# Attention and MoE kernel: new SBUF homes for early x tiles and the normalised staging rows, a later softmax-normalisation schedule, a new logit order and rate, and gate-row sums moved into the hidden phase

A Trainium2 kernel in raw Bass for eight cores, reviewed for correctness before it was run.

## The reference

~~~python
import numpy as np
import jax
import jax.numpy as jnp
def _softmax(x, axis=-1):
    return jax.nn.softmax(x, axis=axis)
def _gelu(x):
    return jax.nn.gelu(x, approximate=True)
def _silu(x):
    return jax.nn.silu(x)
def _sigmoid(x):
    return jax.nn.sigmoid(x)
def _layernorm(x, axis=-1, eps=1e-5):
    m = jnp.mean(x, axis=axis, keepdims=True)
    v = jnp.var(x, axis=axis, keepdims=True)
    return (x - m) / jnp.sqrt(v + eps)
def _scatter_add(tgt, idx, src, axis=0):
    return tgt.at[idx].add(src)
def _segment_sum(src, seg, n):
    return jax.ops.segment_sum(src, seg, n)
kernel_name = 'mk_prb_d1_jaxref_1024_b3e958'
def setup_inputs(seed: int = 0):
    np.random.seed(seed)
    _w = jnp.asarray
    def _L0_attn_setup():
        import jax, jax.numpy as jnp
        import numpy as np
        EMBED_DIM = 1024
        NUM_HEADS = 16
        HEAD_DIM = EMBED_DIM // NUM_HEADS
        key = jax.random.key(seed)
        k1, k2, k3 = jax.random.split(key, 3)
        B, S, E = (2, 2048, EMBED_DIM)
        x = jax.random.normal(k1, (B, S, E), dtype=jnp.float32)
        w_qkv = jax.random.normal(k2, (3 * E, E), dtype=jnp.float32) * (1.0 / np.sqrt(E))
        w_out = jax.random.normal(k3, (E, E), dtype=jnp.float32) * (1.0 / np.sqrt(E))
        return {'x': x, 'w_qkv': w_qkv, 'w_out': w_out}
    _L0_attn_in = _L0_attn_setup()
    def _L0_ffn_setup():
        import jax, jax.numpy as jnp
        import numpy as np
        B, S, D, H, E, K = (4, 2048, 1024, 4096, 4, 2)
        key = jax.random.key(seed)
        ks = jax.random.split(key, 7)
        s1 = 1.0 / np.sqrt(D)
        s2 = 1.0 / np.sqrt(H)
        return {'x': jax.random.normal(ks[0], (B, S, D), jnp.float32), 'w1': jax.random.uniform(ks[1], (E, D, H), jnp.float32, -s1, s1), 'b1': jax.random.uniform(ks[2], (E, H), jnp.float32, -s1, s1), 'w2': jax.random.uniform(ks[3], (E, H, D), jnp.float32, -s2, s2), 'b2': jax.random.uniform(ks[4], (E, D), jnp.float32, -s2, s2), 'wr': jax.random.uniform(ks[5], (D, E), jnp.float32, -s1, s1), 'br': jax.random.uniform(ks[6], (E,), jnp.float32, -s1, s1)}
    _L0_ffn_in = _L0_ffn_setup()
    _d = {
        "L0_attn_x": _L0_attn_in["x"],
        "L0_attn_w_qkv": _L0_attn_in["w_qkv"],
        "L0_attn_w_out": _L0_attn_in["w_out"],
        "L0_ffn_w1": _L0_ffn_in["w1"],
        "L0_ffn_b1": _L0_ffn_in["b1"],
        "L0_ffn_w2": _L0_ffn_in["w2"],
        "L0_ffn_b2": _L0_ffn_in["b2"],
        "L0_ffn_wr": _L0_ffn_in["wr"],
        "L0_ffn_br": _L0_ffn_in["br"],
    }
    _x0 = _d["L0_attn_x"]
    _d["L0_attn_x"] = jax.random.normal(jax.random.fold_in(jax.random.key(seed), 1), (8, 2048, 1024), dtype=_x0.dtype)
    del _x0
    return _d
def reference(L0_attn_x, L0_attn_w_qkv, L0_attn_w_out, L0_ffn_w1, L0_ffn_b1, L0_ffn_w2, L0_ffn_b2, L0_ffn_wr, L0_ffn_br):
    def _L0_attn_ref(x, w_qkv, w_out):
        import jax, jax.numpy as jnp
        import numpy as np
        EMBED_DIM = 1024
        NUM_HEADS = 16
        HEAD_DIM = EMBED_DIM // NUM_HEADS
        B, S, E = x.shape
        H, D = (NUM_HEADS, HEAD_DIM)
        qkv = jnp.einsum('bse,fe->bsf', x, w_qkv)
        qkv = qkv.reshape(B, S, 3, H, D).transpose(2, 0, 3, 1, 4)
        q, k, v = (qkv[0], qkv[1], qkv[2])
        scale = 1.0 / jnp.sqrt(jnp.asarray(D, dtype=x.dtype))
        scores = jnp.einsum('bhqd,bhkd->bhqk', q, k) * scale
        causal = jnp.tril(jnp.ones((S, S), dtype=bool))
        scores = jnp.where(causal, scores, jnp.asarray(-1e+30, dtype=scores.dtype))
        attn = jax.nn.softmax(scores, axis=-1)
        out = jnp.einsum('bhqk,bhkd->bhqd', attn, v)
        out = out.transpose(0, 2, 1, 3).reshape(B, S, E)
        return jnp.einsum('bse,fe->bsf', out, w_out)
    def _L0_ffn_ref(x, w1, b1, w2, b2, wr, br):
        import jax, jax.numpy as jnp
        import numpy as np
        B, S, D, H, E, K = (4, 2048, 1024, 4096, 4, 2)
        Bx, Sx, Dx = x.shape
        xf = x.reshape(-1, Dx)
        logits = xf @ wr + br
        topk_vals, topk_idx = jax.lax.top_k(logits, K)
        gates = jax.nn.softmax(topk_vals, axis=-1)
        h = jax.nn.gelu(jnp.einsum('nd,edh->enh', xf, w1) + b1[:, None, :], approximate=False)
        y = jnp.einsum('enh,ehd->end', h, w2) + b2[:, None, :]
        c = jnp.einsum('eh,ehd->ed', jax.nn.gelu(b1, approximate=False), w2) + b2
        c_sum = c.sum(axis=0)
        yt = jnp.transpose(y, (1, 0, 2))
        y_sel = jnp.take_along_axis(yt, topk_idx[:, :, None], axis=1)
        c_sel = c[topk_idx]
        out = jnp.einsum('nk,nkd->nd', gates, y_sel - c_sel + c_sum[None, None, :])
        return out.reshape(Bx, Sx, Dx)
    x = L0_attn_x
    xn = _layernorm(x, axis=-1)
    x = x + _L0_attn_ref(xn, L0_attn_w_qkv, L0_attn_w_out) + _L0_ffn_ref(xn, L0_ffn_w1, L0_ffn_b1, L0_ffn_w2, L0_ffn_b2, L0_ffn_wr, L0_ffn_br)
    return x
~~~

## The kernel before

This version passed the check below.

Parts that the change does not touch are left out, as marked.

~~~python
import contextlib
import numpy as np
import concourse.bass as bass
import concourse.mybir as mybir
from concourse.bass_utils import run_bass_kernel_spmd
F32 = mybir.dt.float32
BF16 = mybir.dt.bfloat16
I32 = mybir.dt.int32
AF = mybir.ActivationFunctionType
ALU = mybir.AluOpType
AX = mybir.AxisListType
S = 2048
D = 1024
NE = 4
HID = 4096
NTS = 16
NDC = 8
NPAIR = 8
PITCH = 1152
FULL = 1024
CAP = 1088
ENGINES = ("sync", "gpsimd", "tensor", "vector", "scalar")
class _Plan:
    def __init__(self):
        self.blocks = [{e: [] for e in ENGINES}]
        self.conds = {}
    def brk(self, cond=None):
        self.blocks.append({e: [] for e in ENGINES})
        if cond is not None:
# ... lines 30 to 63 left out
def build_nc():
    nc = bass.Bass("TRN2", target_bir_lowering=False)
    x_h = nc.dram_tensor("x", [S, D], F32, kind="ExternalInput")
    wqk_h = nc.dram_tensor("wqk", [NPAIR, 128, 2048], F32, kind="ExternalInput")
    wv_h = nc.dram_tensor("wv", [2, 128, 4096], F32, kind="ExternalInput")
    wo_h = nc.dram_tensor("wo", [128, 8192], F32, kind="ExternalInput")
    w1_h = nc.dram_tensor("w1", [NE, D, HID], F32, kind="ExternalInput")
    b1_h = nc.dram_tensor("b1", [NE, HID], F32, kind="ExternalInput")
    w2_h = nc.dram_tensor("w2", [NE, HID, D], F32, kind="ExternalInput")
    b2_h = nc.dram_tensor("b2", [NE, D], F32, kind="ExternalInput")
    wr_h = nc.dram_tensor("wrt", [NE, D], F32, kind="ExternalInput")
    br_h = nc.dram_tensor("br", [NE], F32, kind="ExternalInput")
    y_h = nc.dram_tensor("y", [S, D], F32, kind="ExternalOutput")
    xn_h = nc.dram_tensor("xn_tm", [S, D], BF16, kind="Internal")
# ... lines 78 to 146 left out
    SMALL = 14080
    assert top[0] <= SMALL, top[0]
    o_xn, o_v, o_g, o_qk = SMALL, SMALL + 32768, SMALL + 65536, SMALL + 81920
    o_p = o_qk + 16384
    o_cat = o_p + 24576
    o_wv = o_cat + 32768
    o_wp = o_wv + 16384
    o_xg = o_wp + 8192
    xn_fm = at("xn_fm", [128, NDC * S], BF16, o_xn)
    v_sb = at("v_sb", [128, NTS * NPAIR * 192], BF16, o_v)
    q_sb = [at(f"q{i}", [128, S], BF16, o_qk + 8192 * i) for i in range(2)]
    k_sb = [at(f"k{i}", [128, S], BF16, o_qk + 4096 + 8192 * i) for i in range(2)]
    p_sb = [at(f"p{i}", [128, 1024], BF16, o_p + 2048 * i) for i in range(3)]
    rcp = at("rcp", [128, 512], F32, o_p + 6144)
    usb = [at(f"usb{i}", [128, 1024], F32, o) for i, o in enumerate((o_wv, o_p + 16384, o_qk, o_qk + 12288))]
    coefT = at("coefT", [128, S], BF16, o_p + 20480)
    cat = at("cat", [128, NPAIR * S], BF16, o_cat)
    wv = [at(f"wv{i}", [128, 4096], BF16, o_wv + 8192 * i) for i in range(2)]
    wo = at("wo_sb", [128, 8192], BF16, o_wv)
    wp = [at(f"wp{i}", [128, 2048], BF16, o_wp + 4096 * i) for i in range(2)]
    wr_bc = at("wr_bc", [128, 4096], F32, o_xg)
    junk = at("junk", [128, 1024], BF16, o_xg + 16384)
    ohB = at("ohB", [128, 64 * 80], BF16, o_xg)
    ohA = [at(f"ohA{i}", [128, 2048], BF16, o_xg + 10240 + 4096 * i) for i in range(2)]
    xt_off = [o_wv + 8192 + 4096 * t for t in range(2)] + [o_p + 4096 * t for t in range(6)] + \
        [o_cat + 4096 * t for t in range(8)]
    xt = [at(f"xt{t}", [128, 2048], F32, xt_off[t]) if t % 2 == 0 else None for t in range(NTS)]
    xr = [at(f"xr{i}", [128, 1024], F32, o) for i, o in
          enumerate((o_wp, o_wp + 4096, o_p + 16384))]
    w1b = [at(f"w1b{i}", [128, 4096], BF16, o_xn + 8192 * i) for i in range(4)]
    h_sb = at("h_sb", [128, 16 * PITCH], BF16, o_v)
    gacc = at("gacc", [128, 1024], F32, o_v + 36864)
    c8 = at("c8", [8, 1024], F32, o_p + 16384)
    cst = at("cst", [128, 1024], BF16, o_wp + 6144)
    dst4 = [at(f"dst{i}", [128, 1024], F32, o_cat + 36864 + 4096 * i) for i in range(4)]
    gw = at("gw", [128, 4096], BF16, o_v + 40960)
    w2b = [at(f"w2b{i}", [128, 4096], BF16, o_qk + 8192 * i) for i in range(4)]
    yacc = at("yacc", [128, 9 * 1024], F32, o_cat)
    xg = at("xg", [128, 8 * PITCH], BF16, o_xg)
    xstA = [at(f"xstA{i}", [128, 1024], BF16, o_p + 8192 + 2048 * i) for i in range(4)]
    xstB = [at(f"xstB{i}", [128, 1024], BF16, o_cat + 36864 + 2048 * i) for i in range(9)]
    assert o_xg + 18432 <= nc.sbuf_top - base, (o_xg + 18432, nc.sbuf_top - base)
    def xtile(ts):
        return xt[ts - ts % 2][:, (ts % 2) * 1024:(ts % 2 + 1) * 1024]
    P01 = nc.alloc_psum_tensor("P01", [128, 1024], F32)
    P23 = nc.alloc_psum_tensor("P23", [128, 1024], F32)
    P45 = nc.alloc_psum_tensor("P45", [128, 1024], F32)
    P67 = nc.alloc_psum_tensor("P67", [128, 1024], F32)
    SB = [P01, P23]
    FB = [P67[:, 0:512], P67[:, 512:1024]]
    ctx = contextlib.ExitStack()
    names = ["SX", "SWR", "SWO", "SWRB", "SB2", "ST", "SV", "SS", "SG", "SXT", "SGW"]
    for pre, n in (("SXD", 8), ("SWV", 2), ("SWQ", 2), ("SXR", 3), ("SY", 3), ("SA", 2),
                   ("SGA", 9), ("SWA", 4), ("SWB", 4), ("SCD", 4), ("SAH", 4), ("SAL", 2), ("SXN", 4)):
        names += [f"{pre}{i}" for i in range(n)]
    sem = {n: ctx.enter_context(nc.semaphore(n)) for n in names}
    C = {n: 0 for n in sem}
    P = _Plan()
# ... lines 205 to 293 left out
    mv3 = mv[:].rearrange("p (t c) -> p t c", c=2)
    def group(key, pre, mms, evict):
        def gen():
            b = bank_i[0] % 2
# ... lines 298 to 310 left out
    def qk_group(hp, tt, isq, eng="vector"):
# ... lines 312 to 314 left out
        def pre():
            return [(f"SWQ{hp % 2}", v_wq[hp])] + [xn_ev[ts] for ts in range(tt * 4, tt * 4 + 4)]
        mms = [lambda t, bank, dc=dc: t.matmul(
            bank, w[:, dc * 256 + o:dc * 256 + o + 128],
            xn_fm[:, dc * S + tt * 512:dc * S + (tt + 1) * 512],
            start=(dc == 0), stop=(dc == NDC - 1)) for dc in range(NDC)]
        def evict(bank, v):
            W("vector", "ST", v)
            if hp == 1 and tt == 0:
# ... lines 324 to 326 left out
            return ("SV", e)
        return group(("q" if isq else "k", hp, tt), pre, mms, evict)
    def v_group(half, ts, on_act):
        def pre():
            return [(f"SWV{half}", 16), xn_ev[ts]]
        mms = [lambda t, bank, dc=dc: t.matmul(
            bank, xn_fm[:, dc * S + ts * 128:dc * S + (ts + 1) * 128],
            wv[half][:, dc * 512:(dc + 1) * 512],
            start=(dc == 0), stop=(dc == NDC - 1)) for dc in range(NDC)]
        def evict(bank, v):
            dst = bass.AP(v_sb, (ts * NPAIR + half * 4) * 192,
                          [[NTS * NPAIR * 192, 128], [192, 4], [128, 2], [1, 64]])
            src = bank.rearrange("p (g h c) -> p g h c", g=4, h=2)
            if on_act:
                W("scalar", "ST", v)
                r = ("SS", I("scalar", "SS", lambda s: s.activation(dst, src, AF.Identity)))
            else:
                W("vector", "ST", v)
                r = ("SV", I("vector", "SV", lambda d: d.tensor_copy(dst, src)))
            v_ev[(half, ts)] = r
            return r
        return group(("v", half, ts), pre, mms, evict)
    def run_all(g):
        for _ in g:
            pass
    def logit(ts, k, half):
        if (ts, k, half) == (2, 0, 0):
            W("vector", "SWRB", v_wr)
            W("vector", "SWR", C["SWR"])
            W("vector", "SG", v_c2)
        if half == 0:
            E("vector", lambda v: v.drain())
        E("vector", lambda v: v.scalar_tensor_tensor(
            junk[:, half * 512:(half + 1) * 512], xtile(ts)[:, half * 512:(half + 1) * 512], mv[:, 2 * ts:2 * ts + 1],
            wr_bc[:, k * 1024 + half * 512:k * 1024 + (half + 1) * 512],
            ALU.subtract, ALU.mult,
            accum_out=lraw[:, half * 64 + ts * 4 + k:half * 64 + ts * 4 + k + 1]))
    xnb = [at(f"xnb{i}", [128, 1024], BF16, o_qk + 8192 + 2048 * i) for i in range(4)]
    def norm_stats(j):
        W("vector", f"SXD{j}", 16)
        for ts in (2 * j, 2 * j + 1):
            for h in range(2):
                E("vector", lambda v, ts=ts, h=h: v.bn_stats(
                    bst[:, (ts % 4) * 12 + h * 6:(ts % 4) * 12 + h * 6 + 6],
                    xtile(ts)[:, h * 512:(h + 1) * 512]))
        E("vector", lambda v: v.drain())
        v_mv = 0
        for ts in (2 * j, 2 * j + 1):
            v_mv = I("vector", "SV", lambda v, ts=ts: v.bn_aggr(
                mv[:, 2 * ts:2 * ts + 2],
# ... lines 377 to 391 left out
    def norm_rows(ts, v_nm):
        W("scalar", "SS", v_nm)
        if ts >= 4:
            W("scalar", "ST", v_tr[ts - 4])
            W("scalar", f"SXN{ts % 4}", C[f"SXN{ts % 4}"])
        v_xn[ts] = I("scalar", "SS", lambda s: s.activation(
            xnb[ts % 4][:], xtile(ts), AF.Identity, bias=nmr_a[:, ts:ts + 1], scale=r_a[:, ts:ts + 1]))
        W("gpsimd", "SS", v_xn[ts])
        I("gpsimd", f"SXN{ts % 4}", lambda e: e.dma_start(
            xn_h.ap()[ts * 128:(ts + 1) * 128, :], xnb[ts % 4][:]), 16)
    def transpose_in(ts):
        tb = SB[ts % 2]
        W("tensor", "SS", v_xn[ts])
        W("tensor", *trg[ts % 2])
        for dc in range(NDC):
            fn = (lambda t, dc=dc: t.matmul(
                tb[:, dc * 128:(dc + 1) * 128], xnb[ts % 4][:, dc * 128:(dc + 1) * 128],
                identb[:], start=True, stop=True))
            if dc < NDC - 1:
                E("tensor", fn)
            else:
                v_tr[ts] = I("tensor", "ST", fn)
    def transpose_out(ts):
        eng = "vector" if ts % 2 == 0 else "scalar"
        W(eng, "ST", v_tr[ts])
        dst = bass.AP(xn_fm, ts * 128, [[NDC * S, 128], [S, NDC], [1, 128]])
        src = SB[ts % 2][:].rearrange("p (c t) -> p c t", t=128)
        if ts % 2 == 0:
            xn_ev[ts] = ("SV", I("vector", "SV", lambda v: v.tensor_copy(dst, src)))
        else:
            xn_ev[ts] = ("SS", I("scalar", "SS", lambda s: s.activation(dst, src, AF.Identity)))
        trg[ts % 2] = xn_ev[ts]
    first_logits = [(ts, k, half) for ts in (2, 3, 8) for k in range(NE) for half in range(2)]
    v_nm = norm_stats(0)
    for j in range(9):
        if j >= 1:
            transpose_out(2 * j - 2)
            transpose_out(2 * j - 1)
        if j < 8:
            norm_rows(2 * j, v_nm)
            norm_rows(2 * j + 1, v_nm)
            if j == 6:
                load_wqk(1)
        if j < 7:
            v_nm = norm_stats(j + 1)
        for _ in range((0, 0, 0, 0, 0, 4, 6, 6, 4)[j]):
            logit(*first_logits.pop(0))
        if 2 <= j < 8:
            for ts in (2 * j - 4, 2 * j - 3):
                run_all(v_group(0, ts, True))
            if j % 2 == 1 and j < 7:
                run_all(qk_group(0, (j - 3) // 2, False))
                run_all(qk_group(0, (j - 3) // 2, True))
        if j < 8:
            transpose_in(2 * j)
            transpose_in(2 * j + 1)
    v_b1c = bias_columns()
    steps = [(hp, qt, kb) for hp in range(NPAIR) for qt in range(4) for kb in range(4 * qt + 3)]
    n_st = len(steps)
    v_qk, v_exp, v_msk, v_av = {}, {}, {}, {}
    v_mult = {}
    last_u = [("SS", v_b1c)] * 2
    u_read = [("SG", C["SG"])]
    pend, later = [], []
    W("scalar", "SV", C["SV"])
    W("scalar", "SG", v_c2)
    W("tensor", "SG", v_c2)
    W("vector", "SG", v_c2)
    for b in range(4):
        W("vector", f"SXN{b}", C[f"SXN{b}"])
    def geom(i):
        hp, qt, kb = steps[i]
        jd = max(kb - 4 * qt, 0)
        blocks = [(kb, 128 * jd, 512 - 128 * jd, 0)]
        if jd == 2:
            blocks.append((kb + 1, 384, 128, 256))
        return hp, qt, kb, blocks, blocks[-1][2] + blocks[-1][3]
    def need(key):
        while key not in done:
            fill(1)
    def emit_qk(i):
        hp, qt, kb, blocks, n = geom(i)
        need(("k", hp, kb // 4))
        need(("q", hp, qt))
        sb = SB[i % 2]
        if i >= 2:
# ... lines 478 to 482 left out
        if kb == 0:
            W("tensor", *q_ev[(hp, qt)])
        for kk, qo, m, o in blocks:
            for h in range(2):
                fn = (lambda t, h=h, kk=kk, qo=qo, m=m, o=o: t.matmul(
                    sb[:, h * 512 + o:h * 512 + o + m],
                    k_sb[hp % 2][h * 64:h * 64 + 64, kk * 128:(kk + 1) * 128],
                    q_sb[hp % 2][h * 64:h * 64 + 64, qt * 512 + qo:(qt + 1) * 512],
                    start=True, stop=True))
                if h == 1 and kk == blocks[-1][0]:
                    v_qk[i] = I("tensor", "ST", fn)
                else:
                    E("tensor", fn)
    def emit_exp(i):
        hp, qt, kb, blocks, n = geom(i)
        W("scalar", "ST", v_qk[i])
        if i >= 3:
# ... lines 500 to 510 left out
    def emit_av(i):
        hp, qt, kb, blocks, n = geom(i)
        if i in v_msk:
            W("tensor", "SV", v_msk[i])
# ... lines 515 to 517 left out
        for kk, qo, m, o in blocks:
            need(("v", half, kk))
            W("tensor", *v_ev[(half, kk)])
        sp = kb == 4 * qt + 2
        p = p_sb[i % 3]
        for h in range(2):
            if kb == 0:
                W("tensor", *last_u[h])
            for kk, qo, m, o in blocks:
                c = (kk * NPAIR + hp) * 192 + h * 64
                fn = (lambda t, h=h, kk=kk, qo=qo, m=m, o=o, c=c: t.matmul(
                    P45[:, h * 512 + qo:(h + 1) * 512], v_sb[:, c:c + 128],
                    p[:, h * 512 + o:h * 512 + o + m], start=(kk == 0), stop=(kk == 4 * qt + 3)))
                if h == 1 and kk == blocks[-1][0]:
                    v_av[i] = I("tensor", "ST", fn)
                else:
                    E("tensor", fn)
        if sp:
            u = usb[3 if hp == 0 and qt < 2 else 0 if hp < 4 else 1 if hp < NPAIR - 1 else 2]
            W("vector", "ST", v_av[i])
            W("vector", *u_read[0])
            for h in range(2):
                last_u[h] = ("SV", I("vector", "SV", lambda v, h=h: v.tensor_copy(
                    u[:, h * 512:(h + 1) * 512], P45[:, h * 512:(h + 1) * 512])))
            pend.append(lambda: normalise(hp, qt, u, last_u[1]))
    def normalise(hp, qt, u, copied):
        W("scalar", *copied)
        W("scalar", *u_read[0])
        E("scalar", lambda s: s.activation(rcp[0:64, :], u[64:128, 0:512], AF.Ln))
        v_ln = I("scalar", "SS", lambda s: s.activation(rcp[64:128, :], u[0:64, 512:1024], AF.Ln))
        W("scalar", "SS", v_ln)
        v_rx = I("scalar", "SS", lambda s: s.activation(rcp[:], rcp[:], AF.Exp, scale=cneg1[:, 0:1]))
        eng, s = ("gpsimd", "SG") if hp < 3 else ("vector", "SV")
        def times():
            W(eng, "SS", v_rx)
            W(eng, *copied)
            for h in range(2):
                r = slice(h * 64, h * 64 + 64)
                v_mult[(hp, qt)] = (s, I(eng, s, lambda e, r=r, h=h: e.tensor_tensor(
                    cat[r, hp * S + qt * 512:hp * S + (qt + 1) * 512],
                    u[r, h * 512:(h + 1) * 512], rcp[r, :], ALU.mult)))
            u_read[0] = v_mult[(hp, qt)]
        later.append(times)
    fq = []
    popped = [0]
    def fill(n):
        while n > 0 and fq:
            try:
                next(fq[0])
                popped[0] += 1
                n -= 1
            except StopIteration:
                fq.pop(0)
        assert n <= 0 or not fq
    dveq = []
    dveq += [lambda a=a: logit(*a) for a in first_logits]
    for ts in (0, 1, 9, 10, 11, 12, 13, 14, 15, 6, 7, 4, 5):
        for k in range(NE):
            for half in range(2):
                dveq.append(lambda ts=ts, k=k, half=half: logit(ts, k, half))
        if ts == 1:
            dveq.append(lambda: values_2())
    def values_2():
        E("vector", lambda v: v.drain())
        W("gpsimd", "SV", I("vector", "SV", lambda v: v.memset(cnt[:, 0:1], 0.0)))
        load_wv(1)
    lgt3 = lgt[:].rearrange("p (t k) -> p t k", k=4)
    rt = {}
    def r_logits():
# ... lines 587 to 714 left out
    def oh_group(e_):
        def pre():
            return [("SV", rt[("low", e_)])]
        mms = [lambda t, bank, ts=ts: t.matmul(
            bank[:, 0:80], ohA[e_ % 2][:, ts * 128:(ts + 1) * 128],
            ohB[:, (ts * 4 + e_) * 80:(ts * 4 + e_ + 1) * 80],
            start=(ts == 0), stop=(ts == 15)) for ts in range(16)]
        def evict(bank, v):
            v_oh[e_] = v
            W("vector", "ST", v)
# ... lines 725 to 778 left out
    def o_group(ts, half):
        def pre():
            return [("SWO", 16), v_mult[(NPAIR - 1, ts // 4)]]
        mms = [lambda t, bank, ec=ec: t.matmul(
            bank, cat[:, ec * S + ts * 128:ec * S + (ts + 1) * 128],
            wo[:, ec * 1024 + half * 512:ec * 1024 + (half + 1) * 512],
            start=(ec == 0), stop=(ec == NDC - 1)) for ec in range(NDC)]
        def evict(bank, v):
            if half == 0:
                W("vector", f"SXR{ts % 3}", v_xr[ts])
# ... lines 789 to 809 left out
    def gather(q, t, buf, free=0):
        W("gpsimd", "SXT", free)
        W("gpsimd", *u_read[0])
        return I("gpsimd", f"SGA{t}", lambda g: g.indirect_dma_start(
            buf[:], None, xn_h.ap(), bass.IndirectOffsetOnAxis(idx_sb[:, q:q + 1], 0)), 16)
    def transpose_rows(t, buf, v_ga):
        W("sync", f"SGA{t}", v_ga)
        C["SXT"] += 16
# ... lines 818 to 821 left out
    for hp in range(NPAIR - 1):
# ... lines 823 to 828 left out
        if hp == 0:
            late = []
            for ts in range(12, 16):
                late.append(v_group(0, ts, False))
            a = [qk_group(0, 2, False), qk_group(0, 2, True)] + late + \
                [qk_group(0, 3, False), qk_group(0, 3, True)] + a
        pair_fill[hp] = [(x, 8) for x in a]
    def cost(i):
        hp, qt, kb, blocks, n = geom(i)
        return 0.14 + 2 * n * 0.00095 + (2.0 if kb == 0 else 0.0)
    emit_qk(0)
    emit_qk(1)
    emit_exp(0)
    dacc = 0.0
    first_rows = list(range(9))
    o_early = [[0, 1], [2, 3], [4]]
    for i in range(n_st):
        hp, qt, kb = steps[i]
        if qt == 0 and kb == 0:
            while fq and hp > 0:
                fill(1)
            fq.extend(g for g, _ in pair_fill[hp])
# ... lines 851 to 853 left out
            if hp == NPAIR - 1:
                W("gpsimd", "ST", C["ST"])
        if hp < NPAIR - 2 and kb == 0 and qt == (0 if hp else 3):
            assert ("k", hp, 3) in done and ("q", hp, 3) in done
            W("gpsimd", "ST", C["ST"])
            load_wqk(hp + 2)
        if hp == 4 and qt == 0 and kb == 2:
            W("gpsimd", "ST", C["ST"])
            W("gpsimd", *u_read[0])
            I("gpsimd", "SWO", lambda g: g.dma_start(wo[:], wo_h.ap()), 16)
        if i + 2 < n_st:
            emit_qk(i + 2)
        if i + 1 < n_st:
            emit_exp(i + 1)
        while later:
            later.pop(0)()
        while pend:
            pend.pop(0)()
        cum += cost(i)
        if hp < NPAIR - 1:
            fill(max(0, int(round(tot * min(1.0, cum / (0.92 * csum_)))) - popped[0]))
        else:
            fill(3 if kb else 10)
        if hp == NPAIR - 1 and qt and kb == 3:
            fq.extend(o_group(ts, half) for ts in o_early[qt - 1] for half in range(2))
        dacc += 2.0 if i < 2 else 0.78 if hp < 4 else 0.72
        while dacc >= 1.0:
            dacc -= 1.0
            if dveq:
                dveq.pop(0)()
        emit_av(i)
        last = kb == 4 * qt + 2
        if hp == 5 and qt == 3 and kb == 8:
            assert not dveq and ("oh", NE - 1) in done
            for eng in ENGINES:
                if eng != "vector":
                    W(eng, "SV", rt["idx"])
                E(eng, lambda e, eng=eng: ne_reg.__setitem__(
                    eng, [e.value_load(t) for t in [nei[0:1, k:k + 1] for k in range(NE)] + [nmxi[0:1, 0:1]]]))
            W("gpsimd", "SV", rt["idx"])
            for b in range(4):
                W("gpsimd", f"SXN{b}", C[f"SXN{b}"])
        if hp == 6 and kb == 0 and qt != 1 and first_rows:
            W("gpsimd", "SXT", C["SXT"])
            W("gpsimd", "ST", v_av[i])
            for t in first_rows[:4]:
                transpose_rows(t, xstA[t % 4], gather(t, t, xstA[t % 4]))
            del first_rows[:4]
        if hp == NPAIR - 1 and last:
            if qt == 0:
                W("sync", "ST", C["ST"])
                W("sync", "SV", C["SV"])
                W("sync", *v_mult[(NPAIR - 2, 3)])
                for ts in range(3):
                    load_xr(ts)
                emit_w1(0, 0)
                emit_w1(0, 1)
    xgv[0] = C["SXT"]
    pend.pop(0)()
    later.pop(0)()
    while fq:
        fill(1)
    o_late = [ts for ts in range(NTS) if ts > o_early[2][-1]]
    W("gpsimd", "ST", C["ST"])
    W("gpsimd", *last_u[1])
    emit_w1(0, 2)
    emit_w1(0, 3)
    for g_ in guard + last_u:
        W("tensor", *g_)
    DENSE = [(6, hc) for hc in (5, 9, 13)] + [(7, hc) for hc in (0, 2, 4, 6, 8, 11)]
    PH = [P45[:, 0:512], P45[:, 512:1024], P67[:, 0:512], P67[:, 512:1024]]
    PY = [P01, P23]
    WIDE = ([(t * 128, 128) for t in (0, 1, 2, 3)] + [(FULL, 64)] + [(t * 128, 128) for t in (4, 5, 6, 7)],
            [(0, 363), (363, 363), (726, 362)])
    EVEN = ([(t * 128, 128) for t in range(8)], [(0, 512), (512, 512)])
    def ffn(slot0, ntiles, first):
        state = {"h": 0, "y": 0, "a": 0, "c": 0, "gw": 0, "gwn": 0, "ts": 0}
        geluv, evict, auxev, hblk, ylast, gel = {}, {}, {}, {}, {}, {}
        def tile_q(e_, t):
            return e_ * 16 + slot0 // 128 + t
        def gathers(e_):
            return {t: gather(tile_q(e_, t), t, xstB[t], C["SXT"]) for t in range(ntiles)}
        def transposes(e_, v_ga):
            for t in range(ntiles):
                transpose_rows(t, xstB[t], v_ga[t])
            xgv[e_] = C["SXT"]
        def scatter(e_, t, v_st, part=0):
# ... lines 941 to 944 left out
            if part:
                r = slice(64 * part - 64, 64 * part)
                I("gpsimd", f"SAH{e_}", lambda g: g.indirect_dma_start(
                    y_h.ap(), bass.IndirectOffsetOnAxis(idx_sb[0:64, e_ * 16 + 8:e_ * 16 + 9], 0),
                    yacc[r, t * 1024:(t + 1) * 1024], None, compute_op=ALU.add), 16)
                return
            if t == 0 and e_ == 3:
# ... lines 952 to 957 left out
        def emit_h(step, cols):
            e_, u = divmod(step, 2)
            if first and step == 0:
                E("scalar", lambda s: s.activation(hfake[:], b1_sb[:], AF.Gelu))
            if u == 0:
                W("tensor", "SXT", xgv[e_])
            for hc in range(16):
# ... lines 965 to 968 left out
                for o, n in cols:
                    i = state["h"]
                    state["h"] += 1
                    bank = PH[i % 4]
                    if i - 4 in geluv:
# ... lines 974 to 980 left out
                        if dc == NDC - 1:
                            v_g = I("tensor", "ST", fn)
                        else:
                            E("tensor", fn)
                    W("scalar", "ST", v_g)
                    col = e_ * 32 + u * 16 + hc
                    geluv[i] = I("scalar", "SS", lambda s, hc=hc, o=o, n=n, bank=bank, col=col: s.activation(
                        h_sb[:, hc * PITCH + o:hc * PITCH + o + n],
                        bank[:, 0:n], AF.Gelu, bias=b1_sb[:, col:col + 1]))
                    gel[(step, hc)] = geluv[i]
                if hc % 4 == 3:
                    hblk[(step, b)] = v_g
                if first and 1 <= step < 4 and hc == 8:
                    load_gw()
                if first and (step, hc) in DENSE:
                    dense()
                if first and step == 0 and o_late:
                    o_tile(o_late.pop(0))
                if first and step == 0 and hc % 4 == 1:
                    W("gpsimd", "ST", v_g)
                    W("gpsimd", *u_read[0])
                    emit_w2(0, hc // 4)
                    if hc == 13:
                        load_gw()
        def py_next():
            i = state["y"]
            if i - 2 in evict:
                W("tensor", "SV", evict[i - 2])
            state["y"] += 1
            return i, PY[i % 2]
        def aux_next():
            i = state["a"]
            if i - 2 in auxev:
                W("tensor", "SV", auxev[i - 2])
            state["a"] += 1
            return i, (P45, P67)[i % 2]
        def g_rows(mms, add=False):
            i, pt = aux_next()
            v_g = 0
            for half in range(2):
                for k, (grp, col, rhs, o, st, sp) in enumerate(mms):
                    fn = (lambda t, grp=grp, col=col, rhs=rhs, o=o, st=st, sp=sp, half=half: t.matmul(
                        pt[32 * grp:32 * grp + 32, half * 512:(half + 1) * 512],
                        bass.AP(hfake, col, [[128, 128], [0, 32]]),
                        rhs[:, o + half * 512:o + (half + 1) * 512], start=st, stop=sp))
                    if half == 1 and k == len(mms) - 1:
                        v_g = I("tensor", "ST", fn)
                    else:
                        E("tensor", fn)
            W("vector", "ST", v_g)
            if add:
                E("vector", lambda v: v.drain())
                auxev[i] = I("vector", "SV", lambda v: v.tensor_tensor(gacc[:], pt[:], gacc[:], ALU.add))
            else:
                auxev[i] = I("vector", "SV", lambda v: v.tensor_copy(gacc[:], pt[:]))
            return v_g
        def g_sum(e_, v_gacc):
            i, pt = aux_next()
            W("tensor", "SV", v_gacc)
            v_g = 0
            for half in range(2):
                v_g = I("tensor", "ST", lambda t, half=half: t.matmul(
                    pt[0:8, half * 512:(half + 1) * 512], sel[:, e_ * 8:e_ * 8 + 8],
                    gacc[:, half * 512:(half + 1) * 512], start=True, stop=True))
            W("vector", "ST", v_g)
            if not state["c"]:
                W("vector", "SB2", 16)
            state["c"] = 1
            E("vector", lambda v: v.drain())
            auxev[i] = I("vector", "SV", lambda v: v.tensor_tensor(c8[:], pt[0:8, :], c8[:], ALU.add))
        def o_tile(ts):
            i, pt = py_next()
            W("tensor", *v_mult[(NPAIR - 1, ts // 4)])
            v_o = 0
            for ec in range(NDC):
                for half in range(2):
                    fn = (lambda t, ec=ec, half=half: t.matmul(
                        pt[:, half * 512:(half + 1) * 512],
                        cat[:, ec * S + ts * 128:ec * S + (ts + 1) * 128],
                        wo[:, ec * 1024 + half * 512:ec * 1024 + (half + 1) * 512],
                        start=(ec == 0), stop=(ec == NDC - 1)))
                    if ec == NDC - 1 and half == 1:
# ... lines 1063 to 1066 left out
            W("vector", "ST", v_o)
            evict[i] = I("vector", "SV", lambda v: v.tensor_tensor(
                xr[ts % 3][:], pt[:], xr[ts % 3][:], ALU.add))
            store_y(ts, evict[i])
        def c_init():
            for b in range(3):
                W("vector", f"SY{b}", C[f"SY{b}"])
            E("vector", lambda v: v.memset(cst[:], 0.0))
            v_c8 = I("vector", "SV", lambda v: v.memset(c8[:], 0.0))
            W("sync", "SV", v_c8)
            I("sync", "SB2", lambda e: e.dma_start(c8[4:8, :], b2_h.ap()), 16)
            for b in range(3):
                W("gpsimd", f"SY{b}", C[f"SY{b}"])
        def load_gw():
            c = state["gwn"]
            if c == 8:
                return
            state["gwn"] += 1
            W("gpsimd", "ST", state["gw"])
            state["gwv"] = I("gpsimd", "SGW", lambda g: g.dma_start(
                gw[:].rearrange("p (hc d) -> p hc d", d=1024),
                w2_h.ap()[NE - 1, c * 512:(c + 1) * 512, :]
                .rearrange("(hc p) d -> p hc d", p=128)), 16)
        def c_final():
# ... lines 1091 to 1094 left out
            W("vector", "SXT", C["SXT"])
        def dense(aux=False):
            ts = state["ts"]
            state["ts"] += 1
# ... lines 1099 to 1115 left out
        def last_tile(t):
            i, pt = py_next()
            q = tile_q(NE - 1, t)
            for half in range(2):
                c = slice(half * 512, (half + 1) * 512)
                v_y = 0
                for hc in range(16):
                    fn = (lambda tt, hc=hc, c=c: tt.matmul(
                        pt[:, c], h_sb[:, hc * PITCH + t * 128:hc * PITCH + t * 128 + 128],
                        w2b[hc // 4][:, (hc % 4) * 1024 + c.start:(hc % 4) * 1024 + c.stop],
                        start=(hc == 0), stop=(hc == 15)))
# ... lines 1127 to 1131 left out
                yc = yacc[:, t * 1024 + half * 512:t * 1024 + (half + 1) * 512]
                evict[i] = I("vector", "SV", lambda v, c=c, yc=yc: v.scalar_tensor_tensor(
                    yc, pt[:, c], gate_sb[:, q:q + 1], yc, ALU.mult, ALU.add))
                W("gpsimd", "SV", evict[i])
                I("gpsimd", f"SAL{half}", lambda g, half=half, yc=yc: g.indirect_dma_start(
                    y_h.ap().rearrange("s (h c) -> (s h) c", h=2),
                    bass.IndirectOffsetOnAxis(idx2[:, half:half + 1], 0), yc, None, compute_op=ALU.add), 16)
        def emit_y(step, tiles):
            e_, u = divmod(step, 2)
            v_ga = 0
            last = len(tiles) - 1
            if first and step == 0:
                c_init()
            for p, (off, rows) in enumerate(tiles):
                t = off // 128
                if p == 1:
                    W("tensor", "SS", geluv[state["h"] - 1])
                if first and step < 6 and p == 1:
                    g_rows([(b, e_ * 32 + u * 16 + 4 * b + j, w2b[b], j * 1024, j == 0, j == 3)
                            for j in range(4) for b in range(4)])
                    v_ga = C["SV"]
                if first and step < 4 and p in (3, last - 1):
                    W("tensor", "SGW", state["gwv"])
                    state["gw"] = g_rows([(j, 3 * 32 + (2 * step + (p > 4)) * 4 + j, gw, j * 1024, True, True)
                                          for j in range(4)], add=(p > 4))
                    v_ga = C["SV"]
                    if p == 3:
                        load_gw()
                if first and (step < 6 and p == 2 or step < 4 and p == last):
                    g_sum(e_ if p == 2 else NE - 1, v_ga)
                if first and step == 6 and 0 < p < 8:
                    dense(True)
                if first and step == 7 and p == last:
                    last_tile(t)
                    break
                i, pt = py_next()
                v_y = 0
                for hc in range(16):
                    b = hc // 4
                    if p == 0:
                        W("tensor", "SS", gel[(step, hc)])
                        if hc % 4 == 0:
# ... lines 1174 to 1176 left out
                    for half in range(2):
                        for k in ((hc,) if rows == 128 else (hc - 1, hc)):
                            r = 0 if rows == 128 else 64 * (k % 2)
                            fn = (lambda tt, b=b, k=k, off=off, rows=rows, r=r, half=half, pt=pt: tt.matmul(
                                pt[r:r + rows, half * 512:(half + 1) * 512],
                                h_sb[:, k * PITCH + off:k * PITCH + off + rows],
                                w2b[b][:, (k % 4) * 1024 + half * 512:(k % 4) * 1024 + (half + 1) * 512],
# ... lines 1184 to 1191 left out
                if u == 0:
                    if p == 0:
                        W("vector", "SA0", C["SA0"])
                        W("vector", "SA1", C["SA1"])
                    evict[i] = I("vector", "SV", lambda v, t=t, gate=gate, pt=pt: v.tensor_scalar_mul(
                        yacc[:, t * 1024:(t + 1) * 1024], pt[:], gate))
                else:
# ... lines 1199 to 1228 left out
        def either(e_):
# ... lines 1230 to 1243 left out
            for s in C:
# ... lines 1245 to 1247 left out
                for arm, c in zip(arms, counts):
                    if c[s] < C[s]:
                        eng = {"ST": "tensor", "SS": "scalar", "SV": "vector"}[s]
                        arm[eng].append(lambda e, s=s, n=C[s] - c[s]: e.drain().then_inc(sem[s], n))
            P.choose(lambda eng: ne_reg[eng][e_] > FULL, arms)
            state["h"] = state["y"] = state["a"] = 0
# ... lines 1254 to 1296 left out
_CACHE = {}
# ... lines 1298 to 1324 left out
~~~

## The change

The change places x tiles 2 and 3 in the second q/k buffer and the `xnb` staging rows in the p/rcp area, so that fewer logits must finish before attention starts. Each normalisation is issued two steps after its last AV matmul and its multiply three steps after, so that scalar, vector and gpsimd do not stall on one another. Tile 2's logits move to the head of `dveq`, whose rate rises to 0.84. In the FFN, the gate-row products of the last expert move from `emit_y` into `emit_h`, where they use the P01/P23 banks.

~~~diff
--- before.py
+++ after.py
@@ -167,9 +167,10 @@
     wr_bc = at("wr_bc", [128, 4096], F32, o_xg)
     junk = at("junk", [128, 1024], BF16, o_xg + 16384)
     ohB = at("ohB", [128, 64 * 80], BF16, o_xg)
     ohA = [at(f"ohA{i}", [128, 2048], BF16, o_xg + 10240 + 4096 * i) for i in range(2)]
-    xt_off = [o_wv + 8192 + 4096 * t for t in range(2)] + [o_p + 4096 * t for t in range(6)] + \
+    xt_off = [o_wv + 8192 + 4096 * t for t in range(2)] + [o_qk + 8192 + 4096 * t for t in range(2)] + \
+        [o_p + 4096 * t for t in range(2, 6)] + \
         [o_cat + 4096 * t for t in range(8)]
     xt = [at(f"xt{t}", [128, 2048], F32, xt_off[t]) if t % 2 == 0 else None for t in range(NTS)]
     xr = [at(f"xr{i}", [128, 1024], F32, o) for i, o in
           enumerate((o_wp, o_wp + 4096, o_p + 16384))]
@@ -349,9 +350,9 @@
     def run_all(g):
         for _ in g:
             pass
     def logit(ts, k, half):
-        if (ts, k, half) == (2, 0, 0):
+        if (ts, k, half) == (3, 0, 0):
             W("vector", "SWRB", v_wr)
             W("vector", "SWR", C["SWR"])
             W("vector", "SG", v_c2)
         if half == 0:
@@ -360,9 +361,9 @@
             junk[:, half * 512:(half + 1) * 512], xtile(ts)[:, half * 512:(half + 1) * 512], mv[:, 2 * ts:2 * ts + 1],
             wr_bc[:, k * 1024 + half * 512:k * 1024 + (half + 1) * 512],
             ALU.subtract, ALU.mult,
             accum_out=lraw[:, half * 64 + ts * 4 + k:half * 64 + ts * 4 + k + 1]))
-    xnb = [at(f"xnb{i}", [128, 1024], BF16, o_qk + 8192 + 2048 * i) for i in range(4)]
+    xnb = [at(f"xnb{i}", [128, 1024], BF16, o_p + 2048 * i) for i in range(4)]
     def norm_stats(j):
         W("vector", f"SXD{j}", 16)
         for ts in (2 * j, 2 * j + 1):
             for h in range(2):
@@ -420,9 +421,9 @@
             xn_ev[ts] = ("SV", I("vector", "SV", lambda v: v.tensor_copy(dst, src)))
         else:
             xn_ev[ts] = ("SS", I("scalar", "SS", lambda s: s.activation(dst, src, AF.Identity)))
         trg[ts % 2] = xn_ev[ts]
-    first_logits = [(ts, k, half) for ts in (2, 3, 8) for k in range(NE) for half in range(2)]
+    first_logits = [(ts, k, half) for ts in (3, 8) for k in range(NE) for half in range(2)]
     v_nm = norm_stats(0)
     for j in range(9):
         if j >= 1:
             transpose_out(2 * j - 2)
@@ -433,9 +434,9 @@
             if j == 6:
                 load_wqk(1)
         if j < 7:
             v_nm = norm_stats(j + 1)
-        for _ in range((0, 0, 0, 0, 0, 4, 6, 6, 4)[j]):
+        for _ in range((0, 0, 0, 0, 0, 3, 3, 3, 3)[j]):
             logit(*first_logits.pop(0))
         if 2 <= j < 8:
             for ts in (2 * j - 4, 2 * j - 3):
                 run_all(v_group(0, ts, True))
@@ -457,9 +458,9 @@
     W("scalar", "SG", v_c2)
     W("tensor", "SG", v_c2)
     W("vector", "SG", v_c2)
     for b in range(4):
-        W("vector", f"SXN{b}", C[f"SXN{b}"])
+        W("scalar", f"SXN{b}", C[f"SXN{b}"])
     def geom(i):
         hp, qt, kb = steps[i]
         jd = max(kb - 4 * qt, 0)
         blocks = [(kb, 128 * jd, 512 - 128 * jd, 0)]
@@ -538,10 +539,11 @@
             W("vector", *u_read[0])
             for h in range(2):
                 last_u[h] = ("SV", I("vector", "SV", lambda v, h=h: v.tensor_copy(
                     u[:, h * 512:(h + 1) * 512], P45[:, h * 512:(h + 1) * 512])))
-            pend.append(lambda: normalise(hp, qt, u, last_u[1]))
-    def normalise(hp, qt, u, copied):
+            copied = last_u[1]
+            pend.append((i + 2, lambda: normalise(i + 3, hp, qt, u, copied)))
+    def normalise(then, hp, qt, u, copied):
         W("scalar", *copied)
         W("scalar", *u_read[0])
         E("scalar", lambda s: s.activation(rcp[0:64, :], u[64:128, 0:512], AF.Ln))
         v_ln = I("scalar", "SS", lambda s: s.activation(rcp[64:128, :], u[0:64, 512:1024], AF.Ln))
@@ -556,9 +558,9 @@
                 v_mult[(hp, qt)] = (s, I(eng, s, lambda e, r=r, h=h: e.tensor_tensor(
                     cat[r, hp * S + qt * 512:hp * S + (qt + 1) * 512],
                     u[r, h * 512:(h + 1) * 512], rcp[r, :], ALU.mult)))
             u_read[0] = v_mult[(hp, qt)]
-        later.append(times)
+        later.append((then, times))
     fq = []
     popped = [0]
     def fill(n):
         while n > 0 and fq:
@@ -570,9 +572,9 @@
                 fq.pop(0)
         assert n <= 0 or not fq
     dveq = []
     dveq += [lambda a=a: logit(*a) for a in first_logits]
-    for ts in (0, 1, 9, 10, 11, 12, 13, 14, 15, 6, 7, 4, 5):
+    for ts in (2, 0, 1, 9, 10, 11, 12, 13, 14, 15, 6, 7, 4, 5):
         for k in range(NE):
             for half in range(2):
                 dveq.append(lambda ts=ts, k=k, half=half: logit(ts, k, half))
         if ts == 1:
@@ -864,20 +866,20 @@
         if i + 2 < n_st:
             emit_qk(i + 2)
         if i + 1 < n_st:
             emit_exp(i + 1)
-        while later:
-            later.pop(0)()
-        while pend:
-            pend.pop(0)()
+        if later and later[0][0] == i:
+            later.pop(0)[1]()
+        if pend and pend[0][0] == i:
+            pend.pop(0)[1]()
         cum += cost(i)
         if hp < NPAIR - 1:
             fill(max(0, int(round(tot * min(1.0, cum / (0.92 * csum_)))) - popped[0]))
         else:
             fill(3 if kb else 10)
         if hp == NPAIR - 1 and qt and kb == 3:
             fq.extend(o_group(ts, half) for ts in o_early[qt - 1] for half in range(2))
-        dacc += 2.0 if i < 2 else 0.78 if hp < 4 else 0.72
+        dacc += 2.0 if i < 2 else 0.84 if hp < 4 else 0.72
         while dacc >= 1.0:
             dacc -= 1.0
             if dveq:
                 dveq.pop(0)()
@@ -908,10 +910,10 @@
                     load_xr(ts)
                 emit_w1(0, 0)
                 emit_w1(0, 1)
     xgv[0] = C["SXT"]
-    pend.pop(0)()
-    later.pop(0)()
+    pend.pop(0)[1]()
+    later.pop(0)[1]()
     while fq:
         fill(1)
     o_late = [ts for ts in range(NTS) if ts > o_early[2][-1]]
     W("gpsimd", "ST", C["ST"])
@@ -989,10 +991,16 @@
                         bank[:, 0:n], AF.Gelu, bias=b1_sb[:, col:col + 1]))
                     gel[(step, hc)] = geluv[i]
                 if hc % 4 == 3:
                     hblk[(step, b)] = v_g
-                if first and 1 <= step < 4 and hc == 8:
+                if first and 1 <= step < 5 and hc in (2, 13):
+                    W("tensor", "SGW", state["gwv"])
+                    k = 2 * step - 2 + (hc == 13)
+                    state["gw"] = g_rows([(j, 3 * 32 + k * 4 + j, gw, j * 1024, True, True)
+                                          for j in range(4)], py_next, evict, hc == 13)
                     load_gw()
+                if first and 1 <= step < 5 and hc == 14:
+                    g_sum(NE - 1, C["SV"], py_next, evict)
                 if first and (step, hc) in DENSE:
                     dense()
                 if first and step == 0 and o_late:
                     o_tile(o_late.pop(0))
@@ -1013,10 +1021,11 @@
             if i - 2 in auxev:
                 W("tensor", "SV", auxev[i - 2])
             state["a"] += 1
             return i, (P45, P67)[i % 2]
-        def g_rows(mms, add=False):
-            i, pt = aux_next()
+        def g_rows(mms, nxt=None, ev=None, add=False):
+            i, pt = (nxt or aux_next)()
+            ev = auxev if ev is None else ev
             v_g = 0
             for half in range(2):
                 for k, (grp, col, rhs, o, st, sp) in enumerate(mms):
                     fn = (lambda t, grp=grp, col=col, rhs=rhs, o=o, st=st, sp=sp, half=half: t.matmul(
@@ -1029,14 +1038,15 @@
                         E("tensor", fn)
             W("vector", "ST", v_g)
             if add:
                 E("vector", lambda v: v.drain())
-                auxev[i] = I("vector", "SV", lambda v: v.tensor_tensor(gacc[:], pt[:], gacc[:], ALU.add))
+                ev[i] = I("vector", "SV", lambda v: v.tensor_tensor(gacc[:], pt[:], gacc[:], ALU.add))
             else:
-                auxev[i] = I("vector", "SV", lambda v: v.tensor_copy(gacc[:], pt[:]))
+                ev[i] = I("vector", "SV", lambda v: v.tensor_copy(gacc[:], pt[:]))
             return v_g
-        def g_sum(e_, v_gacc):
-            i, pt = aux_next()
+        def g_sum(e_, v_gacc, nxt=None, ev=None):
+            i, pt = (nxt or aux_next)()
+            ev = auxev if ev is None else ev
             W("tensor", "SV", v_gacc)
             v_g = 0
             for half in range(2):
                 v_g = I("tensor", "ST", lambda t, half=half: t.matmul(
@@ -1046,9 +1056,9 @@
             if not state["c"]:
                 W("vector", "SB2", 16)
             state["c"] = 1
             E("vector", lambda v: v.drain())
-            auxev[i] = I("vector", "SV", lambda v: v.tensor_tensor(c8[:], pt[0:8, :], c8[:], ALU.add))
+            ev[i] = I("vector", "SV", lambda v: v.tensor_tensor(c8[:], pt[0:8, :], c8[:], ALU.add))
         def o_tile(ts):
             i, pt = py_next()
             W("tensor", *v_mult[(NPAIR - 1, ts // 4)])
             v_o = 0
@@ -1149,17 +1159,10 @@
                 if first and step < 6 and p == 1:
                     g_rows([(b, e_ * 32 + u * 16 + 4 * b + j, w2b[b], j * 1024, j == 0, j == 3)
                             for j in range(4) for b in range(4)])
                     v_ga = C["SV"]
-                if first and step < 4 and p in (3, last - 1):
-                    W("tensor", "SGW", state["gwv"])
-                    state["gw"] = g_rows([(j, 3 * 32 + (2 * step + (p > 4)) * 4 + j, gw, j * 1024, True, True)
-                                          for j in range(4)], add=(p > 4))
-                    v_ga = C["SV"]
-                    if p == 3:
-                        load_gw()
-                if first and (step < 6 and p == 2 or step < 4 and p == last):
-                    g_sum(e_ if p == 2 else NE - 1, v_ga)
+                if first and step < 6 and p == 2:
+                    g_sum(e_, v_ga)
                 if first and step == 6 and 0 < p < 8:
                     dense(True)
                 if first and step == 7 and p == last:
                     last_tile(t)
~~~

## The check

The check is the build for the chip, then a run in the instruction-level simulator with its race detector on. The run must end, and the outputs must be finite and agree with the reference within bounds. The ways it can end:

A. it passes
B. a data race: two accesses to the same memory (SBUF, PSUM or DRAM) that nothing orders, a PSUM bank conflict among them
C. a semaphore race: a wait that different increments can meet, or an increment or clear that is not ordered with a wait and can change what the wait sees
D. deadlock or hang: instructions wait on each other for ever, whether the build finds the cycle, the simulator stops, or the run times out
E. NaN or inf turns up in an output or on the way
F. wrong values: finite, but they differ from the reference by more than the check allows
G. a read of memory that was never written or still holds another tile's data, or an access out of bounds
H. the build refuses the kernel: no space, an operand or instruction that the hardware rules do not allow, or a check of the builder such as low-precision accumulation
I. the chip stops the program with an error

## The review, before the run

**Step numbers.** Each head pair has 3+7+11+15 = 36 steps. A sum group that ends at step i used to run `normalise` at i+1 and `times` at i+2. These now run at i+2 and i+3. Code that reads `u_read[0]` or reuses x or `usb` memory at a fixed step must survive the extra step.

**`usb[0]` against the `wo` load (least trust).**
- `usb[0]` and `wo` both start at `o_wv`. The last user of `usb[0]` is (3,3), which ends at step 143.
- `normalise` is now emitted at 145 and `times` at 146.
- The load sits at `if hp == 4 and qt == 0 and kb == 2`, which is step 146. It stands above `if later and later[0][0] == i`.
- When `W("gpsimd", *u_read[0])` is emitted, `u_read[0]` is therefore still `v_mult[(3, 2)]`. Before the change `times` ran at 145, so the wait named (3,3).
- The other wait is `W("gpsimd", "ST", C["ST"])`. It covers tensor work up to `emit_av(145)`. That includes the copies into `usb[0]`, through `W("tensor", *last_u[h])` at step 144.
- It does not cover scalar's two `Ln` reads of `u`, emitted after `exp(146)`. It does not cover vector's `tensor_tensor` reads either (hp 3 uses vector).
- The DMA that writes `wo` is thus unordered with three readers of the same bytes. The Trainium skill's "Trainium Architecture — The Big Picture" says engines synchronise only through semaphores, so queue timing is no defence.

**x tile 9 against `cat`.**
- Tile 9 lies at `o_cat + 4096`, which is pair 1's part of `cat`.
- `dveq` now holds 4 items of tile 8, 8 of tile 2, 16 of tiles 0 and 1, `values_2`, then tile 9 as items 30–37.
- Pops after step i number 4 + floor(0.84(i−1)): 35 at step 39, 36 at step 40, 37 at step 41.
- Item 36 is `logit(9, 3, 0)`, which reads columns 0–511 on vector. It is emitted at step 40.
- `times` for (1,0) is emitted on gpsimd at step 41 and writes bytes 0–1023 of that tile. Its waits are `v_rx` and `copied`, and `copied` is vector's count from step 38.
- Nothing orders that write after the step-40 logit. Before the change tile 9 finished at step 34, ahead of the copy.
- Item 37 reads only columns 512–1023, so it does not meet this write.
- Tile 10 ends near step 50, well before pair 2's write.

**Closed suspicions.**
- - Tile 3 against `usb[3]`: all 8 logits are popped in the norm loop, and the drains that tile 8's logits emit lie before vector's write of `usb[3]` at step 2.
- Tile 2 against `q_sb[1]`: its logits end at step 11. The visible fill list reaches pair 1's groups near step 14, and their evictions on vector come behind the drain that tile 0's first logit emits.
- `xnb` against `p_sb`/`rcp`: scalar now waits on all four SXN counts, and `v_qk` covers the transposes.
- The wr_bc waits moved to (3,0,0), which is now the first logit.
- Pair boundary: sums end at local steps 35 and 38. `times` runs at 38, before `emit_av(38)` takes `u_read`. `v_mult[(6,3)]` is set in step 254, before the sync wait of that step.
- Tail: exactly one `pend` item remains for `pend.pop(0)[1]()`.
- Deadline at step 209: 170 pops against 162 before, for 8 more items, so the `assert not dveq` margin holds.
- `gw`: one load at step 0, hc 13, then k = 0..7 over steps 1–4. That is eight loads and eight uses, and the last column is 96+31 = 127. Each reload waits on `state["gw"]`.
- `gacc`: its overwrite waits on an ST value later than the preceding `g_sum` matmuls. P01/P23 reuse goes through `py_next` and `evict`.
- Shapes, dtypes and matmul operands are unchanged in kind.

The clobbered bytes could also give wrong numbers, but the race detector should speak first.

A 5%, B 87%, C 1%, D 2%, E 1%, F 3%, G 0.5%, H 0.4%, I 0.1%.

Forecast: B.

## The result

The version failed with a data race.

~~~text
RaceCondition: Single-core race (core 0)
WRITE(cat_116) without proper synchronization with prior op READ(xt8_131) which is DVE instruction #159, but this WRITE is only synchronized with DVE instructions through #157.
Prior Instruction I-23176 : DVE TensorScalarPtr out=[dt.bfloat16@junk_123_set:[[1024, 128], [1, 512]], dt.float32@lraw_63_set+39:[[128, 128], [1, 1]]] in=[dt.float32@xt8_131_set+1024:[[2048, 128], [1, 512]], dt.float32@mv_59_set+18:[[32, 128], [1, 1]], dt.float32@wr_bc_122_set+3072:[[4096, 128], [1, 512]]] op0=AluOpType.subtract reverse0=False op1=AluOpType.mult reverse1=False apply_transpose=False is_tensor_scalar_addr=False is_scalar_tensor_tensor=True is_tensor_tensor_scan=False negate_second_output=False 
Current Instruction I-729 :  PL TensorTensor out=[dt.bfloat16@cat_116_set+2048:[[16384, 64], [1, 512]]] in=[dt.float32@usb0_111_set:[[1024, 64], [1, 512]], dt.float32@rcp_110_set:[[512, 64], [1, 512]]] op=AluOpType.mult  update:S[SG]++1
~~~

## The repair

A later version passed the same check. Against the failing version:

~~~diff
--- before.py
+++ after.py
@@ -853,38 +853,38 @@
             tot = sum(u for _, u in pair_fill[hp])
             cum, csum_ = 0.0, sum(cost(k) for k in range(i, i + 36))
             popped[0] = 0
             if hp == NPAIR - 1:
                 W("gpsimd", "ST", C["ST"])
         if hp < NPAIR - 2 and kb == 0 and qt == (0 if hp else 3):
             assert ("k", hp, 3) in done and ("q", hp, 3) in done
             W("gpsimd", "ST", C["ST"])
             load_wqk(hp + 2)
-        if hp == 4 and qt == 0 and kb == 2:
+        if hp == 4 and qt == 1 and kb == 0:
             W("gpsimd", "ST", C["ST"])
-            W("gpsimd", *u_read[0])
+            W("gpsimd", *v_mult[(3, 3)])
             I("gpsimd", "SWO", lambda g: g.dma_start(wo[:], wo_h.ap()), 16)
         if i + 2 < n_st:
             emit_qk(i + 2)
         if i + 1 < n_st:
             emit_exp(i + 1)
         if later and later[0][0] == i:
             later.pop(0)[1]()
         if pend and pend[0][0] == i:
             pend.pop(0)[1]()
         cum += cost(i)
         if hp < NPAIR - 1:
             fill(max(0, int(round(tot * min(1.0, cum / (0.92 * csum_)))) - popped[0]))
         else:
             fill(3 if kb else 10)
         if hp == NPAIR - 1 and qt and kb == 3:
             fq.extend(o_group(ts, half) for ts in o_early[qt - 1] for half in range(2))
-        dacc += 2.0 if i < 2 else 0.84 if hp < 4 else 0.72
+        dacc += 2.0 if i < 2 else 0.92 if hp == 0 else 0.82 if hp < 4 else 0.72
         while dacc >= 1.0:
             dacc -= 1.0
             if dveq:
                 dveq.pop(0)()
         emit_av(i)
         last = kb == 4 * qt + 2
         if hp == 5 and qt == 3 and kb == 8:
             assert not dveq and ("oh", NE - 1) in done
             for eng in ENGINES:
~~~

## Which parts matter

Each of these was run through the same check:

- only the part of the repair at lines 862 to 864 (from `if hp == 4 and qt == 0 and kb == 2:`) of the failing version: failed with a data race, as before
- only the part of the repair at lines 881 to 881 (from `dacc += 2.0 if i < 2 else 0.84 if hp < 4 else 0.72`) of the failing version: failed with a data race ("RaceCondition: Single-core race (core 0) / WRITE(wo_sb_119) without proper synchronization with prior op READ(usb0_111) which is Activation instruction #263, but this WRITE is only synchronized with Activation instructions through #261. The current op is SDMA packets on SWDGE queue 0 (qPoolDynamic) engines 0,1,2,3,4,5,6,7,8,9,10,11,12,13,14,15 (#25 on engine 0). / Prior Instruction I-25517 : ACT Activation out=[dt.float32@rcp_110_set:[[512, 64], [1, 512]]] in=[dt.float32@usb0_111_set+65536:[[1024, 64], [1, 512]], 0, 1, 0] func=ActivationFunctionType.Ln ")

## Why

The tool names two instructions, and the operands identify both.

**The reader.** It reads `xt8_131_set+1024`, `mv_59_set+18` and `wr_bc_122_set+3072`, and accumulates into `lraw_63_set+39`.
- `mv` index 2·ts = 18 gives ts = 9.
- `wr_bc` offset k·1024 = 3072 gives k = 3, half 0.
- 9·4 + 3 = 39 agrees, so the reader is `logit(9, 3, 0)`.

**The writer.** It is the gpsimd multiply in `times`, with output `cat_116_set+2048`. That is hp·S + qt·512 for hp = 1, qt = 0.
- `xt8` and `cat` both start at `o_cat`, so tile 9 begins at byte 4096, and so does pair 1 of `cat`.
- The multiply writes 512 bf16 values, which are the first 256 floats of tile 9. The logit reads the first 512.

**The order of emission.** The changed `dveq` holds 4 leftover logits, 8 for tile 2, 16 for tiles 0 and 1, `values_2`, then tile 9 as items 30–37. `logit(9, 3, 0)` is item 36.
- Pops after step i total 4 + floor(0.84(i−1)): 35 after steps 38 and 39, and 36 after step 40.
- Sum group (1,0) covers steps 36–38. Its copies, whose count becomes `copied`, come in `emit_av(38)`.
- `times` runs at step 41. It waits on `v_rx` and `copied`, so it knows vector only up to the copies.
- The logit comes after the copies in vector order, so no wait covers it. "through #157" against "#159" fits the second copy, then one projection group's eviction copy that `fill` issues at step 39, then the logit.

Before the change, tile 9 was items 22–29 and finished at step 34, ahead of the copies. Eight extra logits in front, with the rate raised only from 0.78 to 0.84, pushed tile 9's last two logits (items 36 and 37) past the last covered point, and item 36 reads bytes that this multiply writes. The later `times` is not what uncovers it. At the old step 40 the multiply would have been emitted before that step's pops, and the conflict would stand.

**A second fault.** `wo` shares `o_wv` with `usb[0]`. Group (3,3) ends at step 143, so its `normalise` runs at 145 and its `times` at 146. The load at `if hp == 4 and qt == 0 and kb == 2` is also step 146, but above `times`. `u_read[0]` then still names (3,2). The run with only the rate changed reports exactly this: `WRITE(wo_sb_119)` against an `Ln` read of `usb0_111`.

**The repair.** Both parts are needed. Each alone still fails with a data race, and together they pass.
- The rate line gives 4 + floor(34·0.92 + 0.82) = 36 pops after step 36 and 37 after step 38. All of tile 9 is now ahead of the copies, so `copied` covers it.
- The load moves to step 147, after `times`, and waits on `v_mult[(3, 3)]`. That multiply itself waits on `v_rx`, which follows both `Ln` reads.

Both are real orderings, not a silenced check. The first still rests on pop arithmetic, because no wait names the logit.

By the code, `u_read[0]` equals `v_mult[(3, 3)]` at step 147, so the move should be the working part and the rename should only state it (not run alone). The drop from 0.84 to 0.82 for hp 1–3 leaves the step-38 count at 37 and looks unnecessary for this race (not run).

The evidence does not settle what numbers the failing version would have produced.

## On a chip

Yes, it could do harm: if gpsimd's multiply ran before the vector logit, tile 9's expert-3 logits would be computed from overwritten x, and an early `wo` load would spoil the normaliser of group (3,3). This rests on the code and on the Trainium skill's "Trainium Architecture — The Big Picture", which says that engines run in parallel and synchronise only through semaphores. How often the bad order would occur in practice is not shown.

## The review in hindsight

The review was right, and it named both races. The deciding step was to number the queue and count pops: "Item 36 is `logit(9, 3, 0)`, which reads columns 0–511 on vector. It is emitted at step 40." It set this against `copied`, "vector's count from step 38". The tool's operands are that logit and that multiply.

The part-only run also confirmed the `wo` finding, down to the scalar `Ln` as the uncovered reader.

Its least trust went to the `wo` load at step 146; the failing run reported the `cat` race at step 41, but both were real, so that ranking was no error. One small flaw remains. It spoke of "three readers" of `usb[0]`, where `normalise` and `times` issue two `Ln` reads and two multiplies.

## What to carry to other kernels

When work in a paced queue reads memory that is later reused, count the step at which its last item is emitted, and compare it with the count the overwriting engine waits on. Inserting items at the front or changing the rate can move one item past that point. When a producer is deferred by a step, find every fixed-step consumer that waits on a "latest value" variable such as `u_read[0]`. It may silently name the previous producer, and naming the intended one makes the dependency explicit.
